# A change to a kernel

A Trainium2 kernel in Tile for eight cores. Each change is traced through the code before it is run; then its result is given, and at the end why.

## The inputs

From the reference program:

~~~python
kernel_name = 'mk_xattn_ffn_d1_seqx_r8_1ece05'
~~~

The reference program's inputs, by name, type and shape, before any split over the cores:

~~~text
x: bfloat16 [16, 256, 128]
ctx_768: bfloat16 [16, 64, 96]
L0_xattn_Wq: bfloat16 [128, 128]
L0_xattn_bq: bfloat16 [128]
L0_xattn_Wk: bfloat16 [96, 128]
L0_xattn_bk: bfloat16 [128]
L0_xattn_Wv: bfloat16 [96, 128]
L0_xattn_bv: bfloat16 [128]
L0_xattn_Wo: bfloat16 [128, 128]
L0_xattn_bo: bfloat16 [128]
L0_ffn_gate_w: bfloat16 [64, 128]
L0_ffn_gate_bias: bfloat16 [64]
L0_ffn_eg_w: bfloat16 [64, 64, 128]
L0_ffn_eu_w: bfloat16 [64, 64, 128]
L0_ffn_ed_w: bfloat16 [64, 128, 64]
L0_ffn_sg_w: bfloat16 [128, 128]
L0_ffn_su_w: bfloat16 [128, 128]
L0_ffn_sd_w: bfloat16 [128, 128]
~~~

## The kernel

This version passes the check below.

~~~python
import contextlib
import ml_dtypes
import numpy as np
import concourse.bass as bass
from concourse import mybir
from concourse.libnrt import PhysicalAddress, get_dma_mask_from_physical, logical_to_physical_core_id
BF = mybir.dt.bfloat16
F32 = mybir.dt.float32
I32 = mybir.dt.int32
ACT = mybir.ActivationFunctionType
ALU = mybir.AluOpType
AX = mybir.AxisListType
ENG = mybir.EngineType
RG = [list(range(8))]
SHARD = ("core_a", "core_b", "hbm")
SCALE = 1.0 / float(np.sqrt(8.0))
NFIX = 8
NLATE = 32 - NFIX
POOL = (0, 1, 2, 3, 4)
CACT = (5, 6, 7)
NEX = 6
LIMIT = 60.0
SAFE = "the value is a sum of one-hot products with a table of valid offsets"
def input_shard_spec():
    return {
        "x": (SHARD, None, None),
        "ctx_768": (SHARD, None, None),
        "L0_ffn_eg_w": (SHARD, None, None),
        "L0_ffn_eu_w": (SHARD, None, None),
        "L0_ffn_ed_w": (SHARD, None, None),
    }
C_SEL, C_ONE, C_M4, C_IO, C_TL, C_TU, C_EC, C_H, C_END = 0, 256, 320, 324, 388, 452, 516, 518, 534
def _consts():
    c = np.zeros((128, C_END), np.float32)
    for r in range(4):
        for hh in range(4):
            pp, s2 = divmod(hh, 2)
            o = C_SEL + pp * 128 + s2 * 64
            c[32 * r + hh, o : o + 64] = -1.0
    for p in range(128):
        s2 = p // 64
        for pp in range(2):
            o = C_ONE + pp * 32 + pp * 16 + s2 * 8
            c[p, o : o + 8] = 1.0
        c[p, C_M4 + (p % 32) // 8] = 1.0
        c[p, C_H + p // 8] = 1.0
    c[:, C_IO : C_IO + 64] = np.arange(64)[None]
    e = np.arange(64)
    c[:64, C_TL : C_TL + 64] = e[None, :] < e[:, None]
    c[:64, C_TU : C_TU + 64] = e[:, None] < e[None, :]
    c[:64, C_EC] = 128 * e
    c[:, C_EC + 1] = 1.0
    return c.astype(ml_dtypes.bfloat16)
def bc(ap, dim, n):
    shape = list(ap.shape)
    shape[dim] = n
    return ap.broadcast_to(shape)
def kernel(tc, ins, outs):
    nc = tc.nc
    out = outs[0]
    const_d = nc.inline_tensor(_consts(), name="kconst")
    ident_d = nc.inline_tensor(np.eye(128).astype(ml_dtypes.bfloat16), name="kident")
    x, ctx = ins["x"], ins["ctx_768"]
    with tc.sbuf_pool(name="sb", bufs=1) as sb:
        nc.scalar.preload_act_table_set("natural_log_exp_and_others")
        xs = sb.tile([128, 2, 2, 128], BF, name="xs")
        gu_raw = sb.tile([128, 8, 128], BF, name="gu_raw")
        d_raw = sb.tile([128, 8, 64], BF, name="d_raw")
        ctx_s = sb.tile([128, 96], BF, name="ctx_s")
        cst = sb.tile([128, C_END], BF, name="cst")
        idt = sb.tile([128, 128], BF, name="idt")
        bqf = sb.tile([128, 1], F32, name="bqf")
        wq = sb.tile([128, 128], BF, name="wq")
        wk = sb.tile([96, 128], BF, name="wk")
        wv = sb.tile([96, 128], BF, name="wv")
        wo = sb.tile([128, 128], BF, name="wo")
        bqk = sb.tile([128, 2], BF, name="bqk")
        rows = sb.tile([1, 2, 128], BF, name="rows")
        sh_raw = sb.tile([128, 3, 128], BF, name="sh_raw")
        gw_raw = sb.tile([64, 128], BF, name="gw_raw")
        gb = sb.tile([128, 64], BF, name="gb")
        gbc = sb.tile([64, 1], BF, name="gbc")
        sp = nc.sync.dma_start
        sp(out=xs[:].rearrange("p b j h -> p b (j h)"), in_=x.rearrange("b (p j) h -> p b (j h)", j=2))
        sp(out=idt[:], in_=ident_d[:, :])
        sp(out=ctx_s[:], in_=ctx.rearrange("b s c -> (b s) c"))
        sp(out=wk[:], in_=ins["L0_xattn_Wk"][:, :])
        sp(out=wq[:], in_=ins["L0_xattn_Wq"][:, :])
        sp(out=gu_raw[0:64], in_=ins["L0_ffn_eg_w"].rearrange("e i h -> i e h"))
        sp(out=gu_raw[64:128], in_=ins["L0_ffn_eu_w"].rearrange("e i h -> i e h"))
        sp(out=wv[:], in_=ins["L0_xattn_Wv"][:, :])
        sp(out=d_raw[:], in_=ins["L0_ffn_ed_w"].rearrange("e h i -> h e i"))
        sp(out=wo[:], in_=ins["L0_xattn_Wo"][:, :])
        sp(out=rows[:, 1], in_=ins["L0_xattn_bo"].rearrange("(o p) -> o p", o=1))
        sp(out=gw_raw[:], in_=ins["L0_ffn_gate_w"][:, :])
        for i, n in enumerate(("sg", "su", "sd")):
            sp(out=sh_raw[:, i], in_=ins[f"L0_ffn_{n}_w"][:, :])
        po = nc.gpsimd.dma_start
        po(out=cst[:], in_=const_d[:, :])
        po(out=bqk[:, 1:2], in_=ins["L0_xattn_bk"].rearrange("(p o) -> p o", o=1))
        po(out=bqk[:, 0:1], in_=ins["L0_xattn_bq"].rearrange("(p o) -> p o", o=1))
        po(out=rows[:, 0], in_=ins["L0_xattn_bv"].rearrange("(o p) -> o p", o=1))
        po(out=gb[:], in_=bc(ins["L0_ffn_gate_bias"].rearrange("(o e) -> o e", o=1), 0, 128))
        po(out=gbc[:], in_=ins["L0_ffn_gate_bias"].rearrange("(p o) -> p o", o=1))
        ident = idt[:]
        eps = sb.tile([128, 1], F32, name="eps")
        nc.vector.memset(eps[:], 1e-5)
        zer = sb.tile([128, 512], BF, name="zer")
        nc.vector.memset(zer[:], 0.0)
        ones1 = sb.tile([1, 128], BF, name="ones1")
        nc.vector.memset(ones1[:], 1.0)
        vbd = sb.tile([128, 2, 8, 32], BF, name="vbd")
        nc.vector.memset(vbd[:], 0.0)
        combT = sb.tile([128, 512], BF, name="combT")
        nc.vector.memset(combT[64:128], 0.0)
        ex = sb.tile([128, NFIX, 2, 64], BF, name="ex")
        nc.vector.memset(ex[64:128], 0.0)
        exl = sb.tile([128, NEX, 2, 64], BF, name="exl")
        nc.vector.memset(exl[64:128], 0.0)
        prm2 = sb.tile([128, 48], BF, name="prm2")
        nc.vector.memset(prm2[64:128], 0.0)
        biasp = sb.tile([128, 64], F32, name="biasp")
        my_gu = sb.tile([128, 1024], BF, name="my_gu")
        my_d = sb.tile([128, 1024], BF, name="my_d")
        all_gu = sb.tile([128, 8, 1024], BF, name="all_gu")
        all_d = sb.tile([128, 8, 1024], BF, name="all_d")
        w_gu = sb.tile([128, NFIX, 2, 2, 64], BF, name="w_gu")
        w_gul = sb.tile([128, NLATE, 2, 2, 64], BF, name="w_gul")
        w_d = [sb.tile([128, 128], BF, name=f"w_d{j}") for j in range(NFIX)]
        w_dl = sb.tile([128, NLATE, 128], BF, name="w_dl")
        shT = sb.tile([128, 448], BF, name="shT")
        x2h = sb.tile([128, 512], BF, name="x2h")
        res = sb.tile([128, 512], BF, name="res")
        got = [sb.tile([128, 512], BF, name=f"got{r}") for r in range(1, 8)]
        cnt_i = sb.tile([1, 2], I32, name="cnt_i")
        late_i = sb.tile([1, 48], I32, name="late_i")
        rank = sb.tile([64, 1], F32, name="rank")
        agu = all_gu[:].rearrange("p r f -> p (r f)")
        ad = all_d[:].rearrange("p r f -> p (r f)")
        def gather_gu(w, off, j, s2):
            return nc.gpsimd.tensor_copy(w[:, j, :, s2], agu[:, bass.ds(off, 128)].rearrange("p (g i) -> p g i", g=2))
        def gather_d(w, off, j, s2):
            ps = slice(64 * s2, 64 * s2 + 64)
            return nc.gpsimd.tensor_copy((w[j][ps] if isinstance(w, list) else w[ps, j]), ad[ps, bass.ds(off, 128)])
        def fetch_d(w, off, j, s2):
            ps = slice(64 * s2, 64 * s2 + 64)
            return nc.sync.dma_start(out=(w[j][ps] if isinstance(w, list) else w[ps, j]), in_=ad[ps, bass.ds(off, 128)])
        with tc.psum_pool(name="px", bufs=1) as px, tc.sbuf_pool(name="sm", bufs=1) as sm, tc.manual_schedule(engines={ENG.PE, ENG.Activation, ENG.DVE, ENG.SP, ENG.Pool}):
            def ring(shape, dt, name):
                return px.tile(shape, dt, name=name, tag="s", bufs=4)
            def one(tag, shape, dt, name):
                return px.tile(shape, dt, name=name, tag=tag, bufs=1)
            V, A, T = nc.vector, nc.scalar, nc.tensor
            x2 = px.tile([128, 4, 128], F32, name="x2")
            x2f = x2[:].rearrange("p t h -> p (t h)")
            def half(b):
                return slice(256 * b, 256 * b + 256)
            def ln_tiles(n, name):
                return [sb.tile([128, n] + sfx, F32, name=k + name) for k, sfx in (("st", [6]), ("mv", [2]), ("rs", []))]
            def rstd(rs, mv):
                A.activation(rs[:], mv[:, :, 1], ACT.Ln, bias=eps[:])
                A.activation(rs[:], rs[:], ACT.Exp, scale=-0.5)
            def warm(tag, n, cols=512):
                junk = ring([128, 512], F32, "junk") if tag == "s" else one(tag, [128, 512], F32, "junk")
                for _ in range(n):
                    T.matmul(junk[:, 0:cols], zer[:, 0:128], zer[:, 0:cols], start=True, stop=True)
            xn = sb.tile([128, 4, 128], BF, name="xn")
            xT = sb.tile([128, 512], BF, name="xT")
            qT = sb.tile([128, 512], BF, name="qT")
            kT = sb.tile([128, 2, 64], BF, name="kT")
            cT = sb.tile([96, 2, 2, 64], BF, name="cT")
            kbd = sb.tile([128, 2, 4, 64], BF, name="kbd")
            ln1 = [ln_tiles(2, f"a{b}") for b in range(2)]
            xT_ps = [None, None]
            q_ps = [None, None]
            def stats(b):
                st, mv, _ = ln1[b]
                for j in range(2):
                    V.bn_stats(st[:, j], xs[:, b, j])
                for j in range(2):
                    V.bn_aggr(mv[:, j], st[:, j])
            def norm(b, j):
                _, mv, rs = ln1[b]
                V.tensor_scalar(xn[:, 2 * b + j], xs[:, b, j], mv[:, j, 0:1], rs[:, j : j + 1], ALU.subtract, ALU.mult)
            def x_T(b):
                xT_ps[b] = ring([128, 256], BF, "xT_ps")
                for j in range(2):
                    T.transpose(xT_ps[b][:, 128 * j : 128 * j + 128], xn[:, 2 * b + j], ident)
            def q_mm(b):
                q_ps[b] = ring([128, 256], F32, "q_ps")
                T.matmul(q_ps[b][:], wq[:], xT[:, half(b)], start=True, stop=True)
            def k_bd(b):
                (G if b else V).tensor_tensor(kbd[:, b], bc(kT[:, b].unsqueeze(1), 1, 4), bc(cst[:, C_M4 : C_M4 + 4].unsqueeze(2), 2, 64), ALU.mult)
            G = nc.gpsimd
            gbf = sb.tile([64, 1], F32, name="gbf")
            r_gt = sb.tile([64, 64], F32, name="r_gt")
            r_eq = sb.tile([64, 64], F32, name="r_eq")
            prm = sb.tile([64, 64], BF, name="prm")
            ix_i = sb.tile([1, 64], I32, name="ix_i")
            rk = sb.tile([64, 1], F32, name="rk")
            stack = contextlib.ExitStack()
            G.tensor_copy(bqf[:], bqk[:, 0:1])
            cc = stack.enter_context(tc.collective(replica_groups=RG, shared_outs=[all_gu[:], all_d[:]], sems=2))
            qk_m = sb.tile([128, 3], F32, name="qk_m")
            qk_b = sb.tile([128, 1], BF, name="qk_b")
            bnd = sb.tile([1, 1], F32, name="bnd")
            bnd_i = sb.tile([1, 1], I32, name="bnd_i")
            def amax(i, ap):
                V.tensor_reduce(qk_m[:, i : i + 1], ap, AX.X, ALU.max, apply_absolute_value=True)
            warm("moe", 6)
            stats(0)
            cT_ps = one("r", [96, 128], BF, "cT_ps")
            T.transpose(cT_ps[:], ctx_s[:], ident)
            rstd(*ln1[0][:0:-1])
            A.copy(cT[:], bc(cT_ps[:].rearrange("c (b s) -> c b s", b=2).unsqueeze(2), 2, 2))
            stats(1)
            rstd(*ln1[1][:0:-1])
            T.matmul(x2f, ident, xs[:].rearrange("p b j h -> p (b j h)"), start=True, stop=True, skip_group_check=True)
            k_ps = one("c", [128, 2, 64], F32, "k_ps")
            T.matmul(k_ps[:], wk[:], cT[:, :, 0], start=True, stop=True)
            A.activation(kT[:], k_ps[:], ACT.Identity, bias=bqk[:, 1:2])
            norm(0, 0)
            norm(0, 1)
            x_T(0)
            warm("moe", 1)
            norm(1, 0)
            V.tensor_copy(xT[:, half(0)], xT_ps[0][:])
            norm(1, 1)
            q_mm(0)
            x_T(1)
            A.activation(qT[:, half(0)], q_ps[0][:], ACT.Identity, bias=bqk[:, 0:1])
            k_bd(0)
            k_bd(1)
            G.tensor_copy(gbf[:], gbc[:])
            G.tensor_scalar(r_gt[:], gb[0:64], gbf[:], None, ALU.is_gt)
            G.tensor_scalar(r_eq[:], gb[0:64], gbf[:], None, ALU.is_equal)
            amax(2, kT[:].rearrange("p b s -> p (b s)"))
            V.tensor_copy(xT[:, half(1)], xT_ps[1][:])
            tp = one("moe", [128, 8, 128], BF, "tp")
            for e in range(8):
                T.transpose(tp[:, e], gu_raw[:, e], ident)
            q_mm(1)
            amax(0, qT[:, half(0)])
            V.tensor_scalar(qT[:, half(1)], q_ps[1][:], bqf[:], None, ALU.add)
            V.tensor_copy(my_gu[:], tp[:].rearrange("p e f -> p (e f)"))
            amax(1, qT[:, half(1)])
            V.scalar_tensor_tensor(qk_b[:], qk_m[:, 0:1], qk_m[:, 1:2], qk_m[:, 2:3], ALU.max, ALU.mult)
            pT = sb.tile([128, 2, 4, 2, 256], BF, name="pT")
            def scores_T(b, r, m=None):
                rr = slice(32 * r, 32 * r + 32)
                e_ps = ring([128, 2, 256], F32, "e_ps")
                for pp in range(2):
                    T.matmul(e_ps[:, pp], kbd[rr, b, 2 * pp : 2 * pp + 2].rearrange("p h k -> p (h k)"), qT[rr, half(b)], start=True, stop=m is None, tile_position=(32 * r, 0))
                    if m is not None:
                        T.matmul(e_ps[:, pp], cst[rr, C_SEL + 128 * pp : C_SEL + 128 * pp + 128], m[rr, half(b)], start=False, stop=True, tile_position=(32 * r, 0))
                A.activation(pT[:, b, r], e_ps[:], ACT.Exp, scale=SCALE)
            for r in range(3):
                scores_T(0, r)
            warm("r", 2)
            scores_T(0, 3)
            scores_T(1, 0)
            v_ps = one("c", [128, 2, 128], F32, "v_ps")
            for b in range(2):
                T.matmul(v_ps[:, b], cT[:, b].rearrange("c u s -> c (u s)"), wv[:], start=True, stop=False)
                T.matmul(v_ps[:, b], ones1[:], rows[:, 0], start=False, stop=True)
            cc.remote_dma_broadcast_einops(all_gu[:], my_gu[:], remote_sem=cc.sems[0], repeat="R p f -> S p R f")
            G.tensor_tensor(r_eq[:], r_eq[:], cst[0:64, C_TL : C_TL + 64], ALU.mult)
            G.tensor_tensor(r_eq[:], r_eq[:], r_gt[:], ALU.add)
            G.tensor_scalar(biasp[:], gb[:], 0.5, None, ALU.add)
            scores_T(1, 1)
            bd_ps = one("r", [1, 16], F32, "bd_ps")
            T.matmul(bd_ps[:, 0:16], qk_b[:], cst[:, C_H : C_H + 16], start=True, stop=True)
            def v_bd(b):
                vv = v_ps[:, b].rearrange("k (r q d) -> k r q d", r=4, q=4)
                vb = vbd[:, b].rearrange("k p c -> k (p c)").rearrange("k (r z) -> k r z", r=4)
                for s2 in range(2):
                    ps = slice(64 * s2, 64 * s2 + 64)
                    for pp in range(2):
                        o = pp * 48 + s2 * 8
                        V.tensor_copy(vb[ps, :, o : o + 8], vv[ps, :, 2 * pp + s2])
            scores_T(1, 2)
            scores_T(1, 3)
            tp2 = one("moe", [128, 8, 128], BF, "tp2")
            for e in range(8):
                for s2 in range(2):
                    T.transpose(tp2[64 * s2 : 64 * s2 + 64, e], d_raw[:, e], ident)
            v_bd(0)
            V.tensor_reduce(bnd[:], bd_ps[:, 0:16], AX.X, ALU.max)
            V.tensor_scalar(bnd_i[:], bnd[:], LIMIT / SCALE, None, ALU.is_gt)
            v_bd(1)
            sT_ps = one("r", [128, 448], BF, "sT_ps")
            for i in range(3):
                T.transpose(sT_ps[:, 128 * i : 128 * i + 128], sh_raw[:, i], ident)
            T.transpose(sT_ps[:, 384:448], gw_raw[:], idt[0:64, 0:64])
            _, (big,) = nc.values_load_multi_w_load_instructions(bnd_i[0:1, 0:1], min_val=0, max_val=1, skip_runtime_bounds_check_because=SAFE)
            with tc.If(big > 0):
                m_sb = sb.tile([128, 4, 4, 32], BF, name="m_sb")
                mT = sb.tile([128, 512], BF, name="mT")
                V.memset(m_sb[:], 0.0)
                for b in range(2):
                    for r in range(4):
                        rr = slice(32 * r, 32 * r + 32)
                        s_ps = ring([128, 2, 256], F32, "s_ps")
                        for j in range(2):
                            t = 2 * b + j
                            T.matmul(s_ps[:, j], qT[rr, 128 * t : 128 * t + 128], kbd[rr, b].rearrange("p h k -> p (h k)"), start=True, stop=True, tile_position=(32 * r, 0))
                        V.tensor_reduce(m_sb[:, 2 * b : 2 * b + 2, r, 0:4], s_ps[:].rearrange("p j (h k) -> p j h k", h=4), AX.X, ALU.max)
                    mT_ps = ring([128, 256], BF, "mT_ps")
                    for j in range(2):
                        T.transpose(mT_ps[:, 128 * j : 128 * j + 128], m_sb[:, 2 * b + j].rearrange("p r c -> p (r c)"), ident)
                    A.copy(mT[:, half(b)], mT_ps[:])
                    for r in range(4):
                        scores_T(b, r, mT)
            at = sb.tile([128, 512], BF, name="at")
            rd = sb.tile([128, 512], F32, name="rd")
            xn2 = sb.tile([128, 4, 128], BF, name="xn2")
            ln2 = [ln_tiles(2, f"b{b}") for b in range(2)]
            hold = {}
            def attend_mm(b):
                den_ps = ring([128, 256], F32, "den_ps")
                for pp in range(2):
                    for r in range(4):
                        T.matmul(den_ps[32 * r : 32 * r + 32], cst[:, C_ONE + 32 * pp : C_ONE + 32 * pp + 32], pT[:, b, r, pp], start=(pp == 0), stop=(pp == 1), tile_position=(0, 32 * r))
                return den_ps
            def attend_v(b):
                od_ps = one("c" if b == 0 else "moe", [128, 256], F32, "od_ps")
                for pp in range(2):
                    for r in range(4):
                        T.matmul(od_ps[32 * r : 32 * r + 32], vbd[:, b, 2 * r + pp], pT[:, b, r, pp], start=(pp == 0), stop=(pp == 1), tile_position=(0, 32 * r))
                return od_ps
            def attend_ln(b, den_ps):
                A.activation(rd[:, half(b)], den_ps[:], ACT.Ln)
            def attend_rd(b):
                A.activation(rd[:, half(b)], rd[:, half(b)], ACT.Exp, scale=-1.0)
            def attend(b, od_ps):
                V.tensor_tensor(at[:, half(b)], od_ps[:], rd[:, half(b)], ALU.mult)
            def x2_add(b):
                for t in (2 * b, 2 * b + 1):
                    T.matmul(x2[:, t], at[:, 128 * t : 128 * t + 128], wo[:], start=False, stop=True, skip_group_check=True)
            def ln2_stats(b):
                st, mv, rs = ln2[b]
                for j in range(2):
                    V.bn_stats(st[:, j], x2[:, 2 * b + j])
                for j in range(2):
                    V.bn_aggr(mv[:, j], st[:, j])
                rstd(rs, mv)
            def xn2_op(b, j):
                _, mv, rs = ln2[b]
                V.tensor_scalar(xn2[:, 2 * b + j], x2[:, 2 * b + j], mv[:, j, 0:1], rs[:, j : j + 1], ALU.subtract, ALU.mult)
            with stack:
                V.tensor_reduce(rank[:], r_eq[:], AX.X, ALU.add)
                V.tensor_scalar(prm[:], cst[0:64, C_IO : C_IO + 64], rank[:], None, ALU.is_equal)
                V.tensor_copy(my_d[:], tp2[:].rearrange("p e f -> p (e f)"))
                V.tensor_scalar(rk[:], rank[:], float(2 * NFIX), None, ALU.is_ge)
                A.copy(shT[:], sT_ps[:])
                den = [attend_mm(b) for b in range(2)]
                od = [attend_v(0)]
                od.append(attend_v(1))
                ix_ps = one("r", [1, 64], F32, "ix_ps")
                T.matmul(ix_ps[:], cst[0:64, C_EC : C_EC + 1], prm[:], start=True, stop=True)
                for b in range(2):
                    attend_ln(b, den[b])
                for b in range(2):
                    attend_rd(b)
                attend(0, od[0])
                for t in range(4):
                    T.matmul(x2[:, t], ones1[:], rows[:, 1], start=False, stop=True, skip_group_check=True)
                warm("s", 1)
                x2_add(0)
                attend(1, od[1])
                V.tensor_copy(ix_i[:], ix_ps[:])
                x2_add(1)
                ln2_stats(0)
                ln2_stats(1)
                xn2_op(0, 0)
                xn2_op(0, 1)
                xn2_op(1, 0)
                A.preload_act_table_set("silu_and_others")
                warm("c", 4)
                cc.remote_dma_broadcast_einops(all_d[:], my_d[:], remote_sem=cc.sems[1], repeat="R p f -> S p R f")
                nc.gpsimd.tensor_copy(ex[0:64], bc(prm[:, 0 : 2 * NFIX].rearrange("p (j s) -> p j s", s=2).unsqueeze(3), 3, 64))
                cc.wait_inc(cc.sems[0], 16, acquire=[all_gu[:]])
                cc.wait_inc(cc.sems[1], 16, acquire=[all_d[:]])
            th = sb.tile([128, 4, 64], F32, name="th")
            sc = sb.tile([128, 4, 64], F32, name="sc")
            gm = sb.tile([128, 4, 8], F32, name="gm")
            g8 = sb.tile([128, 4, 8], F32, name="g8")
            gk = sb.tile([128, 4, 8], F32, name="gk")
            ms = sb.tile([128, 4, 64], F32, name="ms")
            t8 = sb.tile([128, 4, 8], F32, name="t8")
            ssum = sb.tile([128, 4], F32, name="ssum")
            rsum = sb.tile([128, 4], F32, name="rsum")
            sel = sb.tile([128, 4, 64], F32, name="sel")
            comb = sb.tile([128, 4, 64], BF, name="comb")
            x2T = [None, None]
            def bt(b):
                return slice(2 * b, 2 * b + 2)
            def to_h(b):
                x2T[b] = ring([128, 256], BF, "x2T_ps")
                for j in range(2):
                    T.transpose(x2T[b][:, 128 * j : 128 * j + 128], xn2[:, 2 * b + j], ident)
            def logits(b):
                V.tensor_copy(x2h[:, half(b)], x2T[b][:])
                lg = one("c" if b == 0 else "moe", [128, 2, 64], F32, "lg")
                for j in range(2):
                    t = 2 * b + j
                    T.matmul(lg[:, j], x2h[:, 128 * t : 128 * t + 128], shT[:, 384:448], start=True, stop=True)
                A.activation(th[:, bt(b)], lg[:], ACT.Tanh, scale=0.5)
            def r_sc(b):
                V.scalar_tensor_tensor(sc[:, bt(b)], th[:, bt(b)], 0.5, bc(biasp[:].unsqueeze(1), 1, 2), ALU.mult, ALU.add)
            def r_gm(b):
                V.tensor_reduce(gm[:, bt(b)], sc[:, bt(b)].rearrange("p t (g e) -> p t g e", g=8), AX.X, ALU.max)
            def r_g8(b):
                for t in (2 * b, 2 * b + 1):
                    V.max(g8[:, t], gm[:, t])
            def r_gk(b):
                V.tensor_tensor(gk[:, bt(b)], gm[:, bt(b)], bc(g8[:, bt(b), 3:4], 2, 8), ALU.is_ge)
            def r_ms(b):
                V.tensor_tensor(ms[:, bt(b)].rearrange("p t (g e) -> p (t g) e", g=8), sc[:, bt(b)].rearrange("p t (g e) -> p (t g) e", g=8), bc(gk[:, bt(b)].rearrange("p t g -> p (t g)").unsqueeze(2), 2, 8), ALU.mult)
            def r_t8(b):
                for t in (2 * b, 2 * b + 1):
                    V.max(t8[:, t], ms[:, t])
            def r_sum(b):
                V.tensor_reduce(ssum[:, bt(b)], t8[:, bt(b), 0:6], AX.X, ALU.add)
            def r_sel(b):
                for t in (2 * b, 2 * b + 1):
                    V.scalar_tensor_tensor(sel[:, t], ms[:, t], t8[:, t, 5:6], ms[:, t], ALU.is_ge, ALU.mult)
            def r_eps(b):
                V.tensor_scalar(ssum[:, bt(b)], ssum[:, bt(b)], 1e-8, None, ALU.add)
            def r_rec(b):
                V.reciprocal(rsum[:, bt(b)], ssum[:, bt(b)])
            def r_comb(b):
                for t in (2 * b, 2 * b + 1):
                    V.tensor_scalar(comb[:, t], sel[:, t], rsum[:, t : t + 1], None, ALU.mult)
            def r_combT(b):
                cbT_ps = one("moe" if b else "r", [64, 256], BF, "cbT_ps")
                for j in range(2):
                    T.transpose(cbT_ps[:, 128 * j : 128 * j + 128], comb[:, 2 * b + j], ident)
                V.tensor_copy(combT[0:64, half(b)], cbT_ps[:])
            s_sb = [sm.tile([128, 512], BF, name=f"s_sb{i}") for i in range(NFIX + 2)]
            u_sb = [sm.tile([128, 512], BF, name=f"u_sb{i}") for i in range(NFIX + 1)]
            su_sb = [sm.tile([128, 512], BF, name=f"su_sb{i}") for i in range(NFIX)]
            c_sb = [sm.tile([128, 512], BF, name=f"c_sb{i}") for i in range(3)]
            cu_sb = [sm.tile([128, 512], BF, name=f"cu_sb{i}") for i in range(4)]
            h_sb = [sm.tile([128, 512], BF, name=f"h_sb{i}") for i in range(5)]
            h_sh = sm.tile([128, 512], BF, name="h_sh")
            g_t, u_t, c_t = {}, {}, {}
            def wgu(w, j, g):
                return w[:, j, g].rearrange("p s i -> p (s i)")
            def s_of(j):
                return s_sb[NFIX if j < 0 else j][:]
            def gu_mm(j, t, g):
                t[j] = ring([128, 512], F32, "gu_ps")
                T.matmul(t[j][:], shT[:, 128 * g : 128 * g + 128] if j < 0 else wgu(w_gu, j, g), x2h[:], start=True, stop=True)
            def g_mm(j):
                gu_mm(j, g_t, 0)
            def u_mm(j):
                gu_mm(j, u_t, 1)
            def silu(j):
                A.activation(s_of(j), g_t[j][:], ACT.Silu)
            def pre(j):
                g_mm(j)
                u_mm(j)
                evac(j)
            def evac(j):
                silu(j)
                A.copy(u_sb[j if j >= 0 else NFIX][:], u_t[j][:])
                if j in POOL:
                    nc.gpsimd.tensor_tensor(su_sb[j][:], u_sb[j][:], s_of(j), ALU.mult)
            def cmb(j):
                c_t[j] = ring([128, 512], F32, "c_ps") if j in CACT else one(("c", "moe", "c", "moe", "r")[j], [128, 512], F32, "c_ps")
                T.matmul(c_t[j][:], ex[:, j].rearrange("p s f -> p (s f)"), combT[:], start=True, stop=True)
                if j in CACT:
                    A.copy(c_sb[(j + 1) % 3][:], c_t[j][:])
            def hid(j):
                V.tensor_tensor(h_sb[j % 5][:], (c_sb[(j + 1) % 3] if j in CACT else c_t[j])[:], su_sb[j][:], ALU.mult)
            def gate(j):
                V.tensor_tensor(su_sb[j][:], u_sb[j][:], s_of(j), ALU.mult)
            def down(j):
                for t in range(4):
                    h = (h_sh if j < 0 else h_sb[j % 5])[:, 128 * t : 128 * t + 128]
                    T.matmul(x2[:, t], h, shT[:, 256:384] if j < 0 else w_d[j][:], start=False, stop=True, skip_group_check=True)
            _, offs_po = nc.values_load_multi_w_load_instructions(ix_i[0:1, 0 : 2 * NFIX], engines=[ENG.Pool], min_val=0, max_val=63 * 128, skip_runtime_bounds_check_because=SAFE)
            for s in range(2 * NFIX):
                gather_gu(w_gu, offs_po[s], s // 2, s % 2)
            _, offs_sp = nc.values_load_multi_w_load_instructions(ix_i[0:1, 0 : 2 * NFIX], engines=[ENG.SP], min_val=0, max_val=63 * 128, skip_runtime_bounds_check_because=SAFE)
            for j in range(NFIX):
                fetch_d(w_d, offs_sp[2 * j], j, 0)
            for j in range(6, NFIX):
                fetch_d(w_d, offs_sp[2 * j + 1], j, 1)
            to_h(0)
            xn2_op(1, 1)
            to_h(1)
            logits(0)
            logits(1)
            r_sc(0)
            r_gm(0)
            pre(-1)
            r_g8(0)
            r_sc(1)
            r_gk(0)
            r_gm(1)
            r_ms(0)
            r_g8(1)
            pre(0)
            r_t8(0)
            r_gk(1)
            r_sum(0)
            r_ms(1)
            r_sel(0)
            r_eps(0)
            r_t8(1)
            r_rec(0)
            pre(1)
            for j in range(3):
                gather_d(w_d, offs_po[2 * j + 1], j, 1)
            pre(2)
            r_sum(1)
            r_comb(0)
            r_sel(1)
            r_eps(1)
            r_rec(1)
            pre(3)
            r_combT(0)
            r_comb(1)
            pre(4)
            for j in range(3, 6):
                gather_d(w_d, offs_po[2 * j + 1], j, 1)
            r_combT(1)
            lt = one("r", [64, 64], F32, "lt")
            act_f = sb.tile([64, 1], F32, name="act_f")
            act_b = sb.tile([64, 1], BF, name="act_b")
            pos = sb.tile([64, 1], F32, name="pos")
            for t in range(4):
                T.matmul(lt[:, 0:1], comb[:, t], cst[:, C_EC + 1 : C_EC + 2], start=(t == 0), stop=(t == 3))
            g_mm(5)
            cmb(0)
            cmb(1)
            u_mm(5)
            evac(5)
            V.scalar_tensor_tensor(act_f[:], lt[:, 0:1], 0.0, rk[:], ALU.is_gt, ALU.mult)
            V.tensor_copy(act_b[:], act_f[:])
            V.tensor_tensor(h_sh[:], u_sb[NFIX][:], s_of(-1), ALU.mult)
            lp = one("r", [64, 64], F32, "lp")
            T.matmul(lp[:, 0:1], cst[0:64, C_TU : C_TU + 64], act_b[:], start=True, stop=True)
            hid(0)
            pre(6)
            cmb(2)
            hid(1)
            V.tensor_copy(pos[:], lp[:, 0:1])
            V.tensor_scalar(prm2[0:64], cst[0:64, C_IO : C_IO + 48], pos[:], act_f[:], ALU.is_equal, ALU.mult)
            pre(7)
            cmb(3)
            hid(2)
            li = one("r", [1, 64], F32, "li")
            T.matmul(li[:, 0:48], cst[0:64, C_EC : C_EC + 1], prm2[0:64], start=True, stop=True)
            T.matmul(li[:, 48:49], act_b[:], cst[0:64, C_EC + 1 : C_EC + 2], start=True, stop=True)
            cmb(5)
            gate(5)
            V.tensor_scalar(cnt_i[:, 0:1], li[:, 48:49], 1.0, None, ALU.max)
            V.tensor_copy(late_i[:], li[:, 0:48])
            down(-1)
            cmb(6)
            cmb(4)
            A.copy(exl[0:64], bc(prm2[0:64, 0 : 2 * NEX].rearrange("p (j s) -> p j s", s=2).unsqueeze(3), 3, 64))
            down(0)
            cmb(7)
            for j in range(3, NFIX):
                if j + 1 == NFIX:
                    _, (n,) = nc.values_load_multi_w_load_instructions(cnt_i[0:1, 0:1], min_val=1, max_val=48, skip_runtime_bounds_check_because=SAFE)
                if j < NFIX - 2:
                    down(j - 2)
                hid(j)
                if j < 5:
                    gate(j + 3)
            gp, up, cp = [None] * 2, [None] * 2, [None] * 2
            for i in range(2):
                gp[i], up[i] = ring([128, 512], F32, "g_l"), ring([128, 512], F32, "u_l")
                cp[i] = one("moe" if i else "c", [128, 512], F32, "c_l")
            sl = s_sb[NFIX:] + s_sb[:2]
            s_w, s_wd, s_pe, s_pc, s_a, s_cu, s_h, s_x2, s_done, s_hp = (tc.alloc_semaphore(n) for n in ("s_w", "s_wd", "s_pe", "s_pc", "s_a", "s_cu", "s_h", "s_x2", "s_done", "s_hp"))
            s_d = [tc.alloc_semaphore(f"s_d{i}") for i in range(8)]
            fin = [t[:] for t in (w_dl, w_gul, *w_d[4:], x2h, combT, all_gu, all_d, prm2, exl, x2, res, *h_sb, late_i, *gp, *up, *cp, *sl, *c_sb[:2], *cu_sb)]
            with tc.tile_critical(name="late", done={(s_done, 1): fin}):
                regs = {}
                def late_down(k, ts=range(4), sem=None, count=None):
                    nc.tensor.wait_ge(s_wd, k + 1)
                    nc.tensor.wait_ge(s_d[k % 8], 16 * (k // 8 + 1))
                    nc.tensor.wait_ge(sem or s_h, count or k + 1)
                    for t in ts:
                        m = nc.tensor.matmul(x2[:, t], h_sb[(NFIX + k) % 5][:, 128 * t : 128 * t + 128], w_dl[:, k], start=False, stop=True, skip_group_check=True)
                    return m
                def item_down(k):
                    late_down(k) if k >= 0 else down(NFIX + k)
                def late_h(k, parts=1, eng=nc.vector, sem=s_h):
                    eng.wait_ge(s_a, 2 * k + 2)
                    for i in range(parts):
                        eng.wait_ge(s_cu, k + 1 + (i if eng is nc.vector else 0))
                        cols = slice(512 // parts * i, 512 // parts * (i + 1))
                        eng.tensor_tensor(h_sb[(NFIX + k) % 5][:, cols], sl[k % 4][:, cols], cu_sb[k % 4][:, cols], ALU.mult).then_inc(sem, 1)
                def late_c(k):
                    c = cp[k % 2]
                    if k >= 2:
                        nc.tensor.wait_ge(s_a, 2 * k - 3)
                    if k < NEX:
                        m = nc.tensor.matmul(c[:], exl[:, k].rearrange("p s f -> p (s f)"), combT[:], start=True, stop=True)
                    else:
                        for s2 in range(2):
                            m = nc.tensor.matmul(c[64 * s2 : 64 * s2 + 64], bc(prm2[:, 2 * k + s2 : 2 * k + s2 + 1], 1, 64), combT[:], start=True, stop=True, tile_position=(0, 64 * s2))
                    m.then_inc(s_pc, 1)
                def late_pair(k):
                    b = k % 2
                    if k % 8 == 0:
                        for eng in (ENG.Pool, ENG.SP):
                            _, v = nc.values_load_multi_w_load_instructions(late_i[0:1, 2 * k : 2 * k + 16], engines=[eng], min_val=0, max_val=63 * 128, skip_runtime_bounds_check_because=SAFE)
                            regs.update({(eng, 2 * k + i): v[i] for i in range(16)})
                    if k % 2 == 0:
                        for i in (k, k + 1):
                            gather_gu(w_gul, regs[ENG.Pool, 2 * i], i, 0)
                            gather_gu(w_gul, regs[ENG.Pool, 2 * i + 1], i, 1).then_inc(s_w, 1)
                        nc.gpsimd.wait_ge(s_w, k + 2)
                        for i in (k, k + 1):
                            gather_d(w_dl, regs[ENG.Pool, 2 * i + 1], i, 1).then_inc(s_wd, 1)
                        nc.gpsimd.wait_ge(s_wd, k + 2)
                    if k >= 8:
                        nc.sync.wait_ge(s_pe, 2 * (k - 4) + 1)
                    fetch_d(w_dl, regs[ENG.SP, 2 * k], k, 0).then_inc(s_d[k % 8], 16)
                    if k == 0:
                        late_c(0)
                    nc.tensor.wait_ge(s_w, k + 1)
                    if k >= 2:
                        nc.tensor.wait_ge(s_a, 2 * k - 2)
                    nc.tensor.matmul(gp[b][:], wgu(w_gul, k, 0), x2h[:], start=True, stop=True).then_inc(s_pe, 1)
                    if k >= 2:
                        nc.tensor.wait_ge(s_cu, k - 1)
                    nc.tensor.matmul(up[b][:], wgu(w_gul, k, 1), x2h[:], start=True, stop=True).then_inc(s_pe, 1)
                    if k + 1 < NLATE:
                        late_c(k + 1)
                    item_down(k - 4)
                    nc.scalar.wait_ge(s_pc, k + 1)
                    if k >= 2:
                        nc.scalar.wait_ge(s_cu, k - 1)
                    nc.scalar.copy(c_sb[b][:], cp[b][:]).then_inc(s_a, 1)
                    nc.scalar.wait_ge(s_pe, 2 * k + 1)
                    if k >= 4:
                        nc.scalar.wait_ge(s_h, k - 3)
                    nc.scalar.activation(sl[k % 4][:], gp[b][:], ACT.Silu).then_inc(s_a, 1)
                def late_cu(k, parts=1):
                    nc.vector.wait_ge(s_a, 2 * k + 1)
                    nc.vector.wait_ge(s_pe, 2 * k + 2)
                    if k >= 4:
                        nc.vector.wait_ge(s_h, k - 3)
                    for i in range(parts):
                        cols = slice(512 // parts * i, 512 // parts * (i + 1))
                        nc.vector.tensor_tensor(cu_sb[k % 4][:, cols], up[k % 2][:, cols], c_sb[k % 2][:, cols], ALU.mult).then_inc(s_cu, 1)
                def last_down(k):
                    late_cu(k, 2)
                    if k:
                        late_h(k - 1, 2, eng=nc.gpsimd, sem=s_hp)
                    late_h(k, 2)
                    for i in (3, 2):
                        item_down(k - i)
                    if not k:
                        item_down(-1)
                    for i in range(2):
                        if k:
                            late_down(k - 1, (2 * i, 2 * i + 1), s_hp, i + 1)
                        m = late_down(k, (2 * i, 2 * i + 1), count=max(k, 1) + i)
                    m.then_inc(s_x2, 1)
                    nc.vector.wait_ge(s_x2, 1)
                    nc.vector.tensor_copy(res[:], x2f).then_inc(s_done, 1)
                def late(k):
                    late_pair(k)
                    if k + 1 == NLATE:
                        return last_down(k)
                    with nc.If(n <= 2 * (k + 1)):
                        last_down(k)
                    with nc.Else():
                        late_cu(k)
                        if k:
                            late_h(k - 1)
                        late(k + 1)
                    for eng in (nc.gpsimd, nc.tensor, nc.scalar, nc.vector, nc.sync):
                        eng.nop(nofuse=True)
                late(0)
            with tc.collective(replica_groups=RG, shared_outs=[t[:] for t in got], sems=7) as cc:
                for arm in tc.SwitchCoreId([ENG.Pool, ENG.SP, ENG.Activation]):
                    rank0 = arm.logical - arm.logical % 8
                    r = arm.logical - rank0
                    def mask(a, b):
                        return get_dma_mask_from_physical(*(logical_to_physical_core_id(rank0 + k, arm.node_id_4) for k in (a, b)))
                    if r:
                        pa = PhysicalAddress.from_phys(logical_to_physical_core_id(rank0, arm.node_id_4), node_id=arm.node_id_4)
                        cc.remote_dma(got[r - 1][:], res[:], remote_sem=cc.sems[r - 1], pid=pa.pnc, routing_id=pa.rid, dma_engine_mask=mask(r, 0))
                    else:
                        cc.wait_entry_barrier(synchronizes=[got[0][:]])
                        for k, eng in zip((0, 1, 4, 5, 2, 3, 6, 7), (nc.sync, nc.sync, nc.scalar, nc.scalar, nc.sync, nc.scalar, nc.sync, nc.scalar)):
                            if k:
                                cc.wait_inc(cc.sems[k - 1], mask(k, 0).bit_count(), acquire=[got[k - 1][:]])
                            eng.dma_start(
                                out=out[2 * k : 2 * k + 2].rearrange("b (p j) h -> p b (j h)", j=2),
                                in_=(got[k - 1] if k else res)[:].rearrange("p (b f) -> p b f", b=2))
~~~

## The check

Each version is built for the chip and then run in the instruction-level simulator with its race detector on. The run must end, and the outputs must be finite and agree with the reference within bounds. A version can fail by a data race, a semaphore race, a deadlock, NaN or inf, wrong values, a read of memory that it has not written, or a refusal by the build. The simulator fills memory that was never written with NaN and refuses most reads of bytes that still belong to an earlier tile. Tile gives a tile its slot at its first write; tiles of one tag take their slots in the order in which the code first writes them, while other ready work may be reordered; a deadlock over slots is found when the kernel is built.

## Change 1, to the kernel above

~~~diff
--- before.py
+++ after.py
@@ -151,8 +151,9 @@
             def one(tag, shape, dt, name):
                 return px.tile(shape, dt, name=name, tag=tag, bufs=1)
             V, A, T = nc.vector, nc.scalar, nc.tensor
-            x2 = px.tile([128, 4, 128], F32, name="x2")
-            x2f = x2[:].rearrange("p t h -> p (t h)")
+            x2s = [px.tile([128, 512], F32, name=f"x2_{i}") for i in range(2)]
+            def x2(t):
+                return x2s[t // 2][:, t % 2 * 128 : t % 2 * 128 + 128]
             def half(b):
                 return slice(256 * b, 256 * b + 256)
             def ln_tiles(n, name):
@@ -209,13 +210,14 @@
                 V.tensor_reduce(qk_m[:, i : i + 1], ap, AX.X, ALU.max, apply_absolute_value=True)
             warm("moe", 6)
             stats(0)
-            cT_ps = one("r", [96, 128], BF, "cT_ps")
+            cT_ps = one("moe", [96, 128], BF, "cT_ps")
             T.transpose(cT_ps[:], ctx_s[:], ident)
             rstd(*ln1[0][:0:-1])
             A.copy(cT[:], bc(cT_ps[:].rearrange("c (b s) -> c b s", b=2).unsqueeze(2), 2, 2))
             stats(1)
             rstd(*ln1[1][:0:-1])
-            T.matmul(x2f, ident, xs[:].rearrange("p b j h -> p (b j h)"), start=True, stop=True, skip_group_check=True)
+            for i in range(2):
+                T.matmul(x2s[i][:, 0:256], ident, xs[:].rearrange("p b j h -> p (b j h)")[:, half(i)], start=True, stop=True, skip_group_check=True)
             k_ps = one("c", [128, 2, 64], F32, "k_ps")
             T.matmul(k_ps[:], wk[:], cT[:, :, 0], start=True, stop=True)
             A.activation(kT[:], k_ps[:], ACT.Identity, bias=bqk[:, 1:2])
@@ -256,7 +258,7 @@
                 A.activation(pT[:, b, r], e_ps[:], ACT.Exp, scale=SCALE)
             for r in range(3):
                 scores_T(0, r)
-            warm("r", 2)
+            warm("c", 2)
             scores_T(0, 3)
             scores_T(1, 0)
             v_ps = one("c", [128, 2, 128], F32, "v_ps")
@@ -268,8 +270,8 @@
             G.tensor_tensor(r_eq[:], r_eq[:], r_gt[:], ALU.add)
             G.tensor_scalar(biasp[:], gb[:], 0.5, None, ALU.add)
             scores_T(1, 1)
-            bd_ps = one("r", [1, 16], F32, "bd_ps")
-            T.matmul(bd_ps[:, 0:16], qk_b[:], cst[:, C_H : C_H + 16], start=True, stop=True)
+            bd_ps = x2s[1][0:1, 256:272]
+            T.matmul(bd_ps, qk_b[:], cst[:, C_H : C_H + 16], start=True, stop=True, skip_group_check=True)
             def v_bd(b):
                 vv = v_ps[:, b].rearrange("k (r q d) -> k r q d", r=4, q=4)
                 vb = vbd[:, b].rearrange("k p c -> k (p c)").rearrange("k (r z) -> k r z", r=4)
@@ -285,10 +287,10 @@
                 for s2 in range(2):
                     T.transpose(tp2[64 * s2 : 64 * s2 + 64, e], d_raw[:, e], ident)
             v_bd(0)
-            V.tensor_reduce(bnd[:], bd_ps[:, 0:16], AX.X, ALU.max)
+            V.tensor_reduce(bnd[:], bd_ps, AX.X, ALU.max)
             V.tensor_scalar(bnd_i[:], bnd[:], LIMIT / SCALE, None, ALU.is_gt)
             v_bd(1)
-            sT_ps = one("r", [128, 448], BF, "sT_ps")
+            sT_ps = x2s[0][:, 256:480].bitcast(BF)
             for i in range(3):
                 T.transpose(sT_ps[:, 128 * i : 128 * i + 128], sh_raw[:, i], ident)
             T.transpose(sT_ps[:, 384:448], gw_raw[:], idt[0:64, 0:64])
@@ -336,39 +338,39 @@
                 V.tensor_tensor(at[:, half(b)], od_ps[:], rd[:, half(b)], ALU.mult)
             def x2_add(b):
                 for t in (2 * b, 2 * b + 1):
-                    T.matmul(x2[:, t], at[:, 128 * t : 128 * t + 128], wo[:], start=False, stop=True, skip_group_check=True)
+                    T.matmul(x2(t), at[:, 128 * t : 128 * t + 128], wo[:], start=False, stop=True, skip_group_check=True)
             def ln2_stats(b):
                 st, mv, rs = ln2[b]
                 for j in range(2):
-                    V.bn_stats(st[:, j], x2[:, 2 * b + j])
+                    V.bn_stats(st[:, j], x2(2 * b + j))
                 for j in range(2):
                     V.bn_aggr(mv[:, j], st[:, j])
                 rstd(rs, mv)
             def xn2_op(b, j):
                 _, mv, rs = ln2[b]
-                V.tensor_scalar(xn2[:, 2 * b + j], x2[:, 2 * b + j], mv[:, j, 0:1], rs[:, j : j + 1], ALU.subtract, ALU.mult)
+                V.tensor_scalar(xn2[:, 2 * b + j], x2(2 * b + j), mv[:, j, 0:1], rs[:, j : j + 1], ALU.subtract, ALU.mult)
             with stack:
                 V.tensor_reduce(rank[:], r_eq[:], AX.X, ALU.add)
                 V.tensor_scalar(prm[:], cst[0:64, C_IO : C_IO + 64], rank[:], None, ALU.is_equal)
                 V.tensor_copy(my_d[:], tp2[:].rearrange("p e f -> p (e f)"))
                 V.tensor_scalar(rk[:], rank[:], float(2 * NFIX), None, ALU.is_ge)
-                A.copy(shT[:], sT_ps[:])
+                A.copy(shT[:], sT_ps)
                 den = [attend_mm(b) for b in range(2)]
                 od = [attend_v(0)]
                 od.append(attend_v(1))
-                ix_ps = one("r", [1, 64], F32, "ix_ps")
-                T.matmul(ix_ps[:], cst[0:64, C_EC : C_EC + 1], prm[:], start=True, stop=True)
+                ix_ps = x2s[1][0:1, 256:320]
+                T.matmul(ix_ps, cst[0:64, C_EC : C_EC + 1], prm[:], start=True, stop=True, skip_group_check=True)
                 for b in range(2):
                     attend_ln(b, den[b])
                 for b in range(2):
                     attend_rd(b)
                 attend(0, od[0])
                 for t in range(4):
-                    T.matmul(x2[:, t], ones1[:], rows[:, 1], start=False, stop=True, skip_group_check=True)
+                    T.matmul(x2(t), ones1[:], rows[:, 1], start=False, stop=True, skip_group_check=True)
                 warm("s", 1)
                 x2_add(0)
                 attend(1, od[1])
-                V.tensor_copy(ix_i[:], ix_ps[:])
+                V.tensor_copy(ix_i[:], ix_ps)
                 x2_add(1)
                 ln2_stats(0)
                 ln2_stats(1)
@@ -433,7 +435,7 @@
                 for t in (2 * b, 2 * b + 1):
                     V.tensor_scalar(comb[:, t], sel[:, t], rsum[:, t : t + 1], None, ALU.mult)
             def r_combT(b):
-                cbT_ps = one("moe" if b else "r", [64, 256], BF, "cbT_ps")
+                cbT_ps = one("moe" if b else "c", [64, 256], BF, "cbT_ps")
                 for j in range(2):
                     T.transpose(cbT_ps[:, 128 * j : 128 * j + 128], comb[:, 2 * b + j], ident)
                 V.tensor_copy(combT[0:64, half(b)], cbT_ps[:])
@@ -468,7 +470,7 @@
                 if j in POOL:
                     nc.gpsimd.tensor_tensor(su_sb[j][:], u_sb[j][:], s_of(j), ALU.mult)
             def cmb(j):
-                c_t[j] = ring([128, 512], F32, "c_ps") if j in CACT else one(("c", "moe", "c", "moe", "r")[j], [128, 512], F32, "c_ps")
+                c_t[j] = ring([128, 512], F32, "c_ps") if j in CACT else one(("c", "moe", "c", "moe", "c")[j], [128, 512], F32, "c_ps")
                 T.matmul(c_t[j][:], ex[:, j].rearrange("p s f -> p (s f)"), combT[:], start=True, stop=True)
                 if j in CACT:
                     A.copy(c_sb[(j + 1) % 3][:], c_t[j][:])
@@ -479,7 +481,7 @@
             def down(j):
                 for t in range(4):
                     h = (h_sh if j < 0 else h_sb[j % 5])[:, 128 * t : 128 * t + 128]
-                    T.matmul(x2[:, t], h, shT[:, 256:384] if j < 0 else w_d[j][:], start=False, stop=True, skip_group_check=True)
+                    T.matmul(x2(t), h, shT[:, 256:384] if j < 0 else w_d[j][:], start=False, stop=True, skip_group_check=True)
             _, offs_po = nc.values_load_multi_w_load_instructions(ix_i[0:1, 0 : 2 * NFIX], engines=[ENG.Pool], min_val=0, max_val=63 * 128, skip_runtime_bounds_check_because=SAFE)
             for s in range(2 * NFIX):
                 gather_gu(w_gu, offs_po[s], s // 2, s % 2)
@@ -527,7 +529,7 @@
             for j in range(3, 6):
                 gather_d(w_d, offs_po[2 * j + 1], j, 1)
             r_combT(1)
-            lt = one("r", [64, 64], F32, "lt")
+            lt = one("moe", [64, 64], F32, "lt")
             act_f = sb.tile([64, 1], F32, name="act_f")
             act_b = sb.tile([64, 1], BF, name="act_b")
             pos = sb.tile([64, 1], F32, name="pos")
@@ -541,7 +543,7 @@
             V.scalar_tensor_tensor(act_f[:], lt[:, 0:1], 0.0, rk[:], ALU.is_gt, ALU.mult)
             V.tensor_copy(act_b[:], act_f[:])
             V.tensor_tensor(h_sh[:], u_sb[NFIX][:], s_of(-1), ALU.mult)
-            lp = one("r", [64, 64], F32, "lp")
+            lp = one("c", [64, 64], F32, "lp")
             T.matmul(lp[:, 0:1], cst[0:64, C_TU : C_TU + 64], act_b[:], start=True, stop=True)
             hid(0)
             pre(6)
@@ -552,7 +554,7 @@
             pre(7)
             cmb(3)
             hid(2)
-            li = one("r", [1, 64], F32, "li")
+            li = one("moe", [1, 64], F32, "li")
             T.matmul(li[:, 0:48], cst[0:64, C_EC : C_EC + 1], prm2[0:64], start=True, stop=True)
             T.matmul(li[:, 48:49], act_b[:], cst[0:64, C_EC + 1 : C_EC + 2], start=True, stop=True)
             cmb(5)
@@ -580,15 +582,15 @@
             sl = s_sb[NFIX:] + s_sb[:2]
             s_w, s_wd, s_pe, s_pc, s_a, s_cu, s_h, s_x2, s_done, s_hp = (tc.alloc_semaphore(n) for n in ("s_w", "s_wd", "s_pe", "s_pc", "s_a", "s_cu", "s_h", "s_x2", "s_done", "s_hp"))
             s_d = [tc.alloc_semaphore(f"s_d{i}") for i in range(8)]
-            fin = [t[:] for t in (w_dl, w_gul, *w_d[4:], x2h, combT, all_gu, all_d, prm2, exl, x2, res, *h_sb, late_i, *gp, *up, *cp, *sl, *c_sb[:2], *cu_sb)]
-            with tc.tile_critical(name="late", done={(s_done, 1): fin}):
+            fin = [t[:] for t in (w_dl, w_gul, *w_d[4:], x2h, combT, all_gu, all_d, prm2, exl, *x2s, res, *h_sb, late_i, *gp, *up, *cp, *sl, *c_sb[:2], *cu_sb)]
+            with tc.tile_critical(name="late", done={(s_done, 2): fin}):
                 regs = {}
                 def late_down(k, ts=range(4), sem=None, count=None):
                     nc.tensor.wait_ge(s_wd, k + 1)
                     nc.tensor.wait_ge(s_d[k % 8], 16 * (k // 8 + 1))
                     nc.tensor.wait_ge(sem or s_h, count or k + 1)
                     for t in ts:
-                        m = nc.tensor.matmul(x2[:, t], h_sb[(NFIX + k) % 5][:, 128 * t : 128 * t + 128], w_dl[:, k], start=False, stop=True, skip_group_check=True)
+                        m = nc.tensor.matmul(x2(t), h_sb[(NFIX + k) % 5][:, 128 * t : 128 * t + 128], w_dl[:, k], start=False, stop=True, skip_group_check=True)
                     return m
                 def item_down(k):
                     late_down(k) if k >= 0 else down(NFIX + k)
@@ -665,10 +667,11 @@
                     for i in range(2):
                         if k:
                             late_down(k - 1, (2 * i, 2 * i + 1), s_hp, i + 1)
-                        m = late_down(k, (2 * i, 2 * i + 1), count=max(k, 1) + i)
-                    m.then_inc(s_x2, 1)
+                        late_down(k, (2 * i, 2 * i + 1), count=max(k, 1) + i).then_inc(s_x2, 1)
                     nc.vector.wait_ge(s_x2, 1)
-                    nc.vector.tensor_copy(res[:], x2f).then_inc(s_done, 1)
+                    nc.vector.tensor_copy(res[:, half(0)], x2s[0][:, 0:256]).then_inc(s_done, 1)
+                    nc.scalar.wait_ge(s_x2, 2)
+                    nc.scalar.copy(res[:, half(1)], x2s[1][:, 0:256]).then_inc(s_done, 1)
                 def late(k):
                     late_pair(k)
                     if k + 1 == NLATE:
~~~

### Trace

1. The hunks in order.
- `x2` (one bank) becomes `x2s`, two `[128, 512]` F32 tiles of 2 KiB per partition. Columns 0:256 of each hold tokens; columns 256:512 are spare.
- `cT_ps` moves from tag "r" to "moe".
- The identity matmul that puts `xs` into `x2` becomes two matmuls with `start=True`.
- `warm("r", 2)` becomes `warm("c", 2)`.
- `bd_ps` and `ix_ps` become views of `x2s[1][0:1, 256:...]`; `sT_ps` becomes a BF view of `x2s[0][:, 256:480]`.
- `x2(t)` replaces `x2[:, t]` in all users.
- `cbT_ps` for b=0 goes from "r" to "c"; `cmb(4)` from "r" to "c"; `lt` to "moe"; `lp` to "c"; `li` to "moe".
- `fin` lists both tiles, and `done` becomes `(s_done, 2)`.
- The tail increments `s_x2` twice and copies `res` in halves on two engines.

2. Bank count. Before: `x2` 1, "s" 4, "moe", "c", "r" 1 each, total 8. After: `x2s` 2, "s" 4, "moe" 1, "c" 1, total 8, provided that no "r" remains. The printed "r" users were `cT_ps`, `warm`, `bd_ps`, `sT_ps`, `ix_ps`, `cbT_ps`, `cmb(4)`, `lt`, `lp`, `li`; each has a hunk. Space closes at 8 banks.

3. View shapes. Columns 256:480 of F32 are 224 words, or 448 BF elements, matching `shT` `[128, 448]`. Each transpose writes an even count from a 4-byte boundary (0, 128, 256, 384 elements). `x2(t)` for t=0..3 gives tile 0 columns 0, 128 and tile 1 columns 0, 128. Legal and in range.

4. Early "moe" and "c" order. "moe": warm junk, `cT_ps`, warm junk, `tp`. `A.copy(cT[:], ...)` reads `cT_ps` in the code before the next "moe" write. "c": `k_ps`, warm junk, `v_ps`; the ACT read of `k_ps` precedes the junk. No cycle here.

5. Written bits of `x2s`. The identity matmul sets the bits over columns 0:256 of each tile. Does a later start in the same bank disturb them? `T.transpose(sT_ps[:, ...])` now writes into `x2s[0]`. The Trainium skill (PSUM page) states that a PE transpose of 1- or 2-byte elements clears the bank's bits whatever its flag. It also states that a `first_mm` matmul clears the whole 2 KiB bank on the quadrants it writes. `bd_ps` and `ix_ps`, both `start=True` on partition 0, therefore clear quadrant 0 of `x2s[1]`.

6. Consequence of step 5. The next matmul on the token columns is `T.matmul(x2(t), ones1[:], rows[:, 1], start=False, ...)`. In bank 0 the first three transposes cover 128 partitions, so for t=0 and t=1 that matmul overwrites the residual `x` instead of adding to it. For t=2 and t=3 the same happens on partitions 0 to 31. PE program order puts the identity matmul before the transposes, and the bias matmul after. The residual is lost: finite and wrong, if the run gets that far.

7. Bank collisions on `x2s`: `V.tensor_reduce(bnd[:], bd_ps, ...)`, `A.copy(shT[:], sT_ps)` and `V.tensor_copy(ix_i[:], ix_ps)` now read banks that PE writes for x2. They are accesses to one tile by two engines, and Tile serializes same-bank pairs within a tensor. No race here.

8. Tags at the routing stage. `cbT_ps` b=0 on "c" follows `lg` of b=0, which ACT reads with Tanh in `logits(0)`. b=1 on "moe" follows `lg` of b=1. Both earlier reads precede in the code. Closed.

9. `lt` on "moe" is written after `cbT_ps` b=1, whose copy into `combT` precedes. Then `cmb(0)` takes "c" after `cbT_ps` b=0, also copied. `cmb(1)` takes "moe" while `lt` has its reader, `V.scalar_tensor_tensor(act_f[:], lt[:, 0:1], ...)`, further down. PE waits at `cmb(1)` for DVE; on DVE the `act_f` line needs only `lt` and `rk`, and no `hid` stands before it. A stall, not a cycle.

10. `lp` on "c" is written in the code before `hid(0)`, the reader of `c_t[0]`. PE waits at `lp` for `hid(0)`. DVE before `hid(0)` has `act_f`, `act_b`, `h_sh`; `h_sh` needs only earlier evacuations. `hid(0)` needs `c_t[0]`, already issued on PE, and Pool's `su_sb[0]`. It runs, `lp` proceeds. Then `cmb(2)` on "c" waits for `V.tensor_copy(pos[:], lp[:, 0:1])`; before it DVE has `hid(1)`, whose `c_t[1]` was issued earlier. Again a stall only.

11. `li` on "moe". The "moe" tile before it is `c_t[3]`, since `cmb` uses `("c", "moe", "c", "moe", "c")[j]` and `cmb(3)` comes just before `hid(2)`. `cmb(3)` itself gets the slot after `hid(1)`, which precedes it. Who reads `c_t[3]`? Index 3 is not in `CACT`, so only `hid(3)` does, through `c_t[j]`, in `for j in range(3, NFIX)`.

12. The order of DVE around that point is `hid(2)`, `gate(5)`, `V.tensor_scalar(cnt_i[:, 0:1], li[:, 48:49], ...)`, `V.tensor_copy(late_i[:], li[:, 0:48])`, and then the loop's `hid(3)`.
- PE: `T.matmul(li[:, 0:48], ...)` needs the slot of `c_t[3]`, so it waits for `hid(3)`.
- DVE: `cnt_i` needs `li`, and `hid(3)` is behind `cnt_i`.

13. Could DVE take `hid(3)` before `cnt_i`? The region is opened with `tc.manual_schedule(engines={ENG.PE, ENG.Activation, ENG.DVE, ENG.SP, ENG.Pool})`, which names DVE and PE. The hand-interleaved order within it indicates that the written order is kept on those engines. The Trainium skill describes the VectorE queue as strict FIFO, so once emitted in that order `hid(3)` cannot pass `cnt_i`. The cycle is then closed: `li` on `hid(3)`, `hid(3)` behind `cnt_i`, `cnt_i` on `li`. In the old code `li` followed `lp` on "r", whose reader `pos` stood earlier, so no such wait existed. Were the scheduler free to lift `hid(3)`, the version would proceed to step 6.

14. `cmb(4)` on "c" follows `c_t[2]`, read by `hid(2)` earlier in the code, and `cp` tiles follow `hid(4)` and `hid(3)`. No further cycle.

15. Tail. PE raises `s_x2` to 1 after t=0, 1 and to 2 after t=2, 3, and matmuls complete in order. DVE waits for 1 and copies bank 0 while PE writes bank 1; ACT waits for 2 and copies bank 1. `item_down` work on bank 0 precedes the first increment. Each copy adds 1 to `s_done`, and 2 needs both. `late_down` returns `m`, so `.then_inc` attaches to the matmul. This closes.

16. Weighing. Two faults stand: the slot cycle at `li`, and the cleared bits that lose the residual. The second happens whenever the program runs. The first is met while the build assigns slots, before any simulation, given the kept order on DVE. The forecast is a deadlock found over the "moe" slot; wrong values are the alternative if the scheduler reorders DVE.

Verdict before the run: it deadlocks (chance of passing: 3 in 100).

### Result

The version deadlocked.

~~~text
concourse.bass_interp.DeadlockException: Deadlock detected!
Tile li_841 (needed by I-842, InstMatmult from kernel.py::558) is waiting for a slot of tag 'moe' of pool 'px' (bufs=1); all of that tag's slots are held by c_ps_838.
If the tiles on a line above must be live at the same time, raise bufs= for their tag or give some of them another tag.
Core 0, ins I-843, InstMatmult from kernel.py::559 deadlocked waiting for instruction I-842, InstMatmult from kernel.py::558 to start in instruction I-843
Core 0, ins I-845, InstMatmult from kernel.py::474 deadlocked waiting for instruction I-843, InstMatmult from kernel.py::559 to start in instruction I-845
Core 0, ins I-846, InstTensorCopy from kernel.py::476 deadlocked waiting for instruction I-845, InstMatmult from kernel.py::474 to complete in instruction I-846
Core 0, ins I-848, InstTensorScalarPtr from kernel.py::562 deadlocked waiting for instruction I-842, InstMatmult from kernel.py::558 to complete in instruction I-848
Core 0, ins I-848, InstTensorScalarPtr from kernel.py::562 deadlocked waiting for instruction I-843, InstMatmult from kernel.py::559 to complete in instruction I-848
Core 0, ins I-849, InstTensorCopy from kernel.py::563 deadlocked waiting for instruction I-842, InstMatmult from kernel.py::558 to complete in instruction I-849
Core 0, ins I-849, InstTensorCopy from kernel.py::563 deadlocked waiting for instruction I-848, InstTensorScalarPtr from kernel.py::562 to start in instruction I-849
Core 0, ins I-850, InstMatmult from kernel.py::484 deadlocked waiting for instruction I-845, InstMatmult from kernel.py::474 to start in instruction I-850
Core 0, ins I-851, InstMatmult from kernel.py::484 deadlocked waiting for instruction I-850, InstMatmult from kernel.py::484 to start in instruction I-851
Core 0, ins I-852, InstMatmult from kernel.py::484 deadlocked waiting for instruction I-851, InstMatmult from 
~~~

## Trying a fix

Steps 11 to 13 found the deadlock: `li_841` waits for the "moe" slot held by `c_ps_838`, which is `c_t[3]`, while I-848, the `cnt_i` line, stands before `hid(3)`. Steps 5 and 6 found the lost residual. The repair needs an idle place for `li` and intact bits on the token columns.

~~~diff
--- before.py
+++ after.py
@@ -217,6 +217,4 @@
             stats(1)
             rstd(*ln1[1][:0:-1])
-            for i in range(2):
-                T.matmul(x2s[i][:, 0:256], ident, xs[:].rearrange("p b j h -> p (b j h)")[:, half(i)], start=True, stop=True, skip_group_check=True)
             k_ps = one("c", [128, 2, 64], F32, "k_ps")
             T.matmul(k_ps[:], wk[:], cT[:, :, 0], start=True, stop=True)
@@ -295,4 +293,6 @@
                 T.transpose(sT_ps[:, 128 * i : 128 * i + 128], sh_raw[:, i], ident)
             T.transpose(sT_ps[:, 384:448], gw_raw[:], idt[0:64, 0:64])
+            for i in range(2):
+                T.matmul(x2s[i][:, 0:256], ident, xs[:].rearrange("p b j h -> p (b j h)")[:, half(i)], start=True, stop=True, skip_group_check=True)
             _, (big,) = nc.values_load_multi_w_load_instructions(bnd_i[0:1, 0:1], min_val=0, max_val=1, skip_runtime_bounds_check_because=SAFE)
             with tc.If(big > 0):
@@ -360,5 +360,5 @@
                 od.append(attend_v(1))
                 ix_ps = x2s[1][0:1, 256:320]
-                T.matmul(ix_ps, cst[0:64, C_EC : C_EC + 1], prm[:], start=True, stop=True, skip_group_check=True)
+                T.matmul(ix_ps, cst[0:64, C_EC : C_EC + 1], prm[:], start=False, stop=True, skip_group_check=True)
                 for b in range(2):
                     attend_ln(b, den[b])
@@ -555,7 +555,7 @@
             cmb(3)
             hid(2)
-            li = one("moe", [1, 64], F32, "li")
-            T.matmul(li[:, 0:48], cst[0:64, C_EC : C_EC + 1], prm2[0:64], start=True, stop=True)
-            T.matmul(li[:, 48:49], act_b[:], cst[0:64, C_EC + 1 : C_EC + 2], start=True, stop=True)
+            li = x2s[1][0:1, 320:384]
+            T.matmul(li[:, 0:48], cst[0:64, C_EC : C_EC + 1], prm2[0:64], start=False, stop=True, skip_group_check=True)
+            T.matmul(li[:, 48:49], act_b[:], cst[0:64, C_EC + 1 : C_EC + 2], start=False, stop=True, skip_group_check=True)
             cmb(5)
             gate(5)
~~~

`li` no longer asks for the slot of `c_t[3]`. The identity matmuls now follow every clearing write; they clear the bits of the spare columns but keep `sT_ps` data. `ix_ps` then overwrites columns 256:320 and `li` 320:369, each first written there with `start=False`. Bank waits on `bnd`, `shT`, `ix_i` and `late_i` go forward. The total stays at 8 banks. The BF view in an F32 tile and the split tail remain the main risks. Chance of passing: 84 in 100.

The patched version passed the check.

The pass confirms that the slot cycle is gone and the values agree. The patched version was not run on a chip. It cures the fault and keeps the two banks, but the identity matmul of `x2s[1]` now waits for the read of `bnd`. No run tested the moved matmuls or the `ix_ps` flag alone. The forecast's "each first written there with `start=False`" is false for 256:272, which `bd_ps` wrote earlier with `start=True`.

## Why change 1 failed

The rule that decides is that a slot is released only after every access of its tile. In the first kernel `li` was on "r", where the earlier tile `lp` is read by `pos` beforehand.

The second fault has its own rule, from the Trainium skill's PSUM page: a clear covers the whole bank on the quadrants written, and a later matmul without it overwrites where the bits are still clear. In the first kernel `bd_ps`, `sT_ps` and `ix_ps` lay in the bank of "r", away from the residual.

On a chip. The build stops while the instructions are being ordered, so no program exists and nothing reaches a chip.

The trace in hindsight. The trace's forecast of a deadlock was right, and steps 11 to 13 decided it. Step 14 leaves out one tile: with change 1 the tile directly before `cp[1]` on "moe" is `li`, read by `cnt_i` and `late_i`, and it stands between `c_t[3]`, read by `hid(3)`, and `cp[1]`. In the patched version the tile directly before is `c_t[3]` again. Step 13 rested on a reading of `manual_schedule`, which the message bears out: on PE, I-845, the matmul of `cmb(5)`, waits for I-843, the second matmul into `li`, to start. The second fault, of steps 5 and 6, was mended before any run reached it, so no run showed it; it stands on the code and the PSUM rule.

To carry over. When a PSUM tile is moved to another single-slot tag, find the last reader of the tile before it on that tag, and check that this reader does not wait, by its place on its engine or through other engines, for the first write of the new tile or for anything that needs that write. When it is moved into a bank that holds a running sum, check also that no write to it clears the sum's written bits once the sum has begun and while matmuls are still to be added.
